# A change to a kernel

A Trainium2 kernel in Tile for eight cores. Each change is traced through the code before it is run; then its result is given, and at the end why.

## The inputs

From the reference program:

~~~python
kernel_name = 'mk_seq_preln_d1_jaxref_r8_290538'
~~~

The reference program's inputs, by name, type and shape, before any split over the cores:

~~~text
L0_attn_x: bfloat16 [4, 1024, 128]
L0_attn_wq: bfloat16 [128, 128]
L0_attn_wk: bfloat16 [128, 128]
L0_attn_wv: bfloat16 [128, 128]
L0_attn_wo: bfloat16 [128, 128]
L0_attn_bo: bfloat16 [128]
L0_ffn_router_w: bfloat16 [8, 128]
L0_ffn_w1: bfloat16 [8, 256, 128]
L0_ffn_b1: bfloat16 [8, 256]
L0_ffn_w2: bfloat16 [8, 128, 256]
L0_ffn_b2: bfloat16 [8, 128]
~~~

## The kernel

This version passes the check below.

~~~python
from concourse import mybir, bass
from concourse.replica_groups import get_cc_xor_peer_info
BF = mybir.dt.bfloat16
F32 = mybir.dt.float32
ACT = mybir.ActivationFunctionType
ALU = mybir.AluOpType
ENG = mybir.EngineType
def input_shard_spec():
    return {"L0_attn_x": (("core_a", "core_b"), None, None)}
def kernel(tc, ins, outs):
    nc = tc.nc
    out = outs[0]
    x = ins["L0_attn_x"]
    mult, add, sub, vmax, vmin = ALU.mult, ALU.add, ALU.subtract, ALU.max, ALU.min
    peh = nc.tensor.partition_id() % 2
    dvh = nc.vector.partition_id() % 2
    poh = nc.gpsimd.partition_id() % 2
    with (
        tc.sbuf_pool(name="const", bufs=1) as cp,
        tc.sbuf_pool(name="work", bufs=1) as wp,
        tc.sbuf_pool(name="gel", bufs=5) as gp,
        tc.psum_pool(name="psm", bufs=1) as pm,
    ):
        ov = out.rearrange("b s h -> (b s) h").rearrange("(r p j) h -> p r (j h)", r=8, p=128)
        every = wp.tile([128, 2, 8, 256], BF, name="every")
        ob = wp.tile([128, 2, 256], BF, name="ob")
        w1T = wp.tile([128, 16, 128], BF, name="w1T")
        w2T = wp.tile([128, 16, 128], BF, name="w2T")
        xm = wp.tile([128, 512], BF, name="xm")
        cB = wp.tile([128, 512], BF, name="cB")
        at = wp.tile([128, 512], BF, name="at")
        wT = wp.tile([128, 3, 128], BF, name="wT")
        cx = wp.tile([128, 32, 16], BF, name="cx")
        rdyn = wp.tile([128, 2], BF, name="rdyn")
        rdyn2 = wp.tile([128, 2], BF, name="rdyn2")
        order_region = tc.manual_schedule(engines={ENG.PE, ENG.DVE, ENG.Activation, ENG.Pool})
        order_region.__enter__()
        with tc.psum_pool(name="psa", bufs=1) as pa:
            xa = wp.tile([128, 8, 128], BF, name="xa")
            xv = x[0, :, :].rearrange("(g p j) h -> p g j h", g=2, j=4)
            wn = wp.tile([128, 4, 128], BF, name="wn")
            nc.sync.dma_start(out=xa[:].rearrange("p (g j) h -> p g j h", g=2), in_=xv)
            nc.scalar.dma_start(out=wn[:, 0, :], in_=ins["L0_attn_wk"][:, :])
            nc.scalar.add_instruction(mybir.InstLoadActFuncSet(
                name=nc.get_next_instruction_name(), act_func_set_id=6,
                engine=ENG.Activation, ins=[], outs=[]))
            for i, n in ((1, "wq"), (2, "wv"), (3, "wo")):
                nc.sync.dma_start(out=wn[:, i, :], in_=ins["L0_attn_" + n][:, :])
            w1n = wp.tile([128, 16, 128], BF, name="w1n")
            nc.sync.dma_start(out=w1n[:], in_=ins["L0_ffn_w1"][:, :, :].rearrange("e (q c) h -> (e q) c h", c=16))
            b1 = wp.tile([128, 16], BF, name="b1")
            nc.sync.dma_start(out=b1[:], in_=ins["L0_ffn_b1"][:, :].rearrange("e (q c) -> (e q) c", c=16))
            bo_col = wp.tile([128, 1], BF, name="bo_col")
            nc.sync.dma_start(out=bo_col[:], in_=ins["L0_attn_bo"][:].rearrange("(p o) -> p o", o=1))
            w2n = wp.tile([128, 8, 256], BF, name="w2n")
            rwn = wp.tile([128, 128], BF, name="rwn")
            nc.vector.memset(rwn[:], 0.0)
            nc.sync.dma_start(out=rwn[0:8, :], in_=ins["L0_ffn_router_w"][:, :])
            b2n = wp.tile([128, 128], BF, name="b2n")
            nc.vector.memset(b2n[:], 0.0)
            nc.sync.dma_start(out=b2n[0:8, :], in_=ins["L0_ffn_b2"][:, :])
            nc.sync.dma_start(out=w2n[:], in_=ins["L0_ffn_w2"][:, :, :].rearrange("e h f -> h e f"))
            bo_z = wp.tile([128, 128], BF, name="bo_z")
            nc.vector.memset(bo_z[:], 0.0)
            nc.sync.dma_start(out=bo_z[0:1, :], in_=ins["L0_attn_bo"][:].rearrange("(o p) -> o p", o=1))
            ones = cp.tile([128, 256], BF, name="ones")
            nc.vector.memset(ones[:], 1.0)
            mean = cp.tile([128, 1], BF, name="mean")
            nc.vector.memset(mean[:], 1.0 / 128)
            eps5 = cp.tile([128, 1], F32, name="eps5")
            nc.vector.memset(eps5[:], 1e-5)
            eps6 = cp.tile([128, 1], F32, name="eps6")
            nc.vector.memset(eps6[:], 1e-6)
            onesz = cp.tile([128, 128], BF, name="onesz")
            nc.vector.memset(onesz[:], 1.0)
            nc.vector.memset(onesz[:, 0:1], 0.0)
            ksb = wp.tile([128, 176], BF, name="ksb")
            nc.vector.memset(ksb[:], 0.0)
            e0 = cp.tile([128, 128], BF, name="e0")
            def diagm(name, off, dia, n=128, eng=None):
                t = cp.tile([n, n], BF, name=name)
                (eng or nc.gpsimd).memset(t[:], off)
                def fin():
                    nc.gpsimd.affine_select(out=t[:], in_=t[:], compare_op=ALU.not_equal, fill=dia,
                                            base=0, pattern=[[-1, n]], channel_multiplier=1)
                return t, fin
            def band(t, n, width, chan):
                nc.gpsimd.affine_select(out=t[:], in_=t[:], compare_op=ALU.is_ge, fill=0.0,
                                        base=0, pattern=[[1, n]], channel_multiplier=-chan)
                nc.gpsimd.affine_select(out=t[:], in_=t[:], compare_op=ALU.is_ge, fill=0.0,
                                        base=width - 1, pattern=[[-1, n]], channel_multiplier=chan)
            ident, f_ident = diagm("ident", 0.0, 1.0)
            f_ident()
            cen, f_cen = diagm("cen", -1.0 / 128, 127.0 / 128, eng=nc.vector)
            nident, f_nident = diagm("nident", 0.0, -1.0, eng=nc.vector)
            m16 = cp.tile([128, 16], BF, name="m16")
            nc.vector.memset(m16[:], 1.0)
            nc.vector.memset(rdyn[:, bass.ds(dvh, 1)], 0.0)
            selD = cp.tile([128, 512], BF, name="selD")
            selE = cp.tile([128, 128], BF, name="selE")
            f_cen()
            f_nident()
            nc.gpsimd.memset(rdyn2[:, bass.ds(poh, 1)], 0.0)
            nc.gpsimd.affine_select(out=m16[:], in_=m16[:], compare_op=ALU.is_ge, fill=0.0,
                                    base=0, pattern=[[-8, 16]], channel_multiplier=1)
            nc.gpsimd.affine_select(out=m16[:], in_=m16[:], compare_op=ALU.is_ge, fill=0.0,
                                    base=7, pattern=[[8, 16]], channel_multiplier=-1)
            mask = cp.tile([128, 16, 8], BF, name="mask")
            nc.gpsimd.tensor_copy(out=mask[:], in_=m16[:].unsqueeze(2).to_broadcast([128, 16, 8]))
            maskf = mask[:].rearrange("p a b -> p (a b)")
            nc.gpsimd.memset(selE[:], 1.0 / 16)
            band(selE, 128, 16, 16)
            nc.gpsimd.memset(selD[:], 1.0)
            wu = pm.tile([128, 256], F32, name="wu", tag="o1")
            def warm(n):
                for _ in range(n):
                    nc.tensor.matmul(wu[:], ones[:, 0:128], ones[:], start=True, stop=True)
            nc.tensor.matmul(wu[:, 0:128], ones[:, 0:128], ones[:, bass.ds(peh * 128, 128)], start=True, stop=True)
            warm(5)
            def nudge():
                nc.tensor.matmul(wu[:, 0:64], ones[:, 0:128], ones[:, 0:64], start=True, stop=True)
            st = wp.tile([128, 8, 6], F32, name="st")
            mv = wp.tile([128, 8, 2], F32, name="mv")
            lv = wp.tile([128, 8], F32, name="lv")
            rs = wp.tile([128, 8], F32, name="rs")
            def loc(h, j):
                return bass.ds(h * 4 + j, 1) if j < 4 else bass.ds((1 - h) * 4 + j - 4, 1)
            def stats(g):
                def ag(j):
                    nc.vector.bn_aggr(out=mv[:, j, :], in_=st[:, j, :])
                for i in range(4):
                    j = 4 * g + i
                    nc.vector.bn_stats(out=st[:, j, :], in_=xa[:, loc(dvh, j), :].rearrange("p a b -> p (a b)"))
                    if i:
                        ag(j - 1)
                ag(4 * g + 3)
            def rstd(g):
                s = slice(4 * g, 4 * g + 4)
                nc.scalar.activation(out=lv[:, s], in_=mv[:, s, 1], func=ACT.Ln, bias=eps5[:], scale=1.0)
                nc.scalar.activation(out=rs[:, s], in_=lv[:, s], func=ACT.Exp, scale=-0.5)
            xT = wp.tile([128, 2, 512], BF, name="xT")
            xTps = []
            def xtrans(g):
                t = pa.tile([128, 512], BF, name="xTp", tag=f"c{g}")
                for i in range(4):
                    nc.tensor.transpose(t[:, i * 128:(i + 1) * 128],
                                        xa[:, loc(peh, 4 * g + i), :].rearrange("p a b -> p (a b)"), ident[:])
                xTps.append(t)
            krs = []
            def kraw(g):
                kp = pa.tile([128, 4, 128], F32, name="kp", tag=f"c{2 + g}")
                for i in range(4):
                    nc.tensor.matmul(kp[:, i, :], xT[:, g, i * 128:(i + 1) * 128], wT[:, 0, :], start=True, stop=True)
                krs.append(kp)
            xs = wp.tile([128, 8, 128], BF, name="xs")
            w10 = wp.tile([128, 16], BF, name="w10")
            def xscale(g):
                h4 = poh * 4 if g == 0 else (1 - poh) * 4
                s4 = slice(4 * g, 4 * g + 4)
                nc.gpsimd.tensor_tensor(out=xs[:, s4, :], in0=xa[:, bass.ds(h4, 4), :],
                                        in1=rs[:, s4].unsqueeze(2).to_broadcast([128, 4, 128]), op=mult)
            ks = wp.tile([128, 2, 512], BF, name="ks")
            ke = wp.tile([128, 2, 512], BF, name="ke")
            kA = wp.tile([128, 8, 128], BF, name="kA")
            kB = wp.tile([128, 8, 128], BF, name="kB")
            def kscale(g):
                nc.vector.tensor_tensor(out=ks[:, g, :].rearrange("p (a b) -> p a b", a=4), in0=krs[g][:],
                                        in1=rs[:, 4 * g:4 * g + 4].unsqueeze(2).to_broadcast([128, 4, 128]), op=mult)
            def kexp(g):
                nc.scalar.activation(out=ke[:, g, :], in_=ks[:, g, :], func=ACT.Exp)
            def flat(t, g):
                return t[:, 4 * g:4 * g + 4, :].rearrange("p a b -> p (a b)")
            def krelu(g):
                nc.vector.tensor_scalar(out=flat(kB, g), in0=ks[:, g, :], scalar1=0.0, scalar2=None, op0=vmax)
            def kmin(g):
                nc.vector.tensor_scalar(out=flat(kA, g), in0=ke[:, g, :], scalar1=1.0, scalar2=None, op0=vmin)
            def gmm(g, src, first=False, last=False):
                for j in range(4 * g, 4 * g + 4):
                    f, l = first and j % 4 == 0, last and j % 4 == 3
                    nc.tensor.matmul(ksm, src[:, j, :], ones[:, 0:1], start=f, stop=l, skip_group_check=True)
                    nc.tensor.matmul(gT, xs[:, j, :], src[:, j, :], start=f, stop=l, skip_group_check=True)
            w1p = {}
            def w1trans(g, tag):
                t = pm.tile([128, 4, 128], F32, name="w1p", tag=tag)
                for i in range(4):
                    c = 4 * g + i
                    nc.tensor.matmul(t[:, i, :], w1n[:, c, :], ident[:], start=True, stop=False)
                    nc.tensor.matmul(t[:, i, :], w10[:, c:c + 1].to_broadcast([128, 128]), nident[:], start=False, stop=True)
                w1p[g] = t
            def w1evac(g):
                nc.scalar.copy(out=w1T[:, 4 * g:4 * g + 4, :], in_=w1p[g][:])
            def w2trans(g, pool, tag):
                t = pool.tile([128, 8, 128], BF, name="w2p", tag=tag)
                for i in range(8):
                    nc.tensor.transpose(t[:, i, :], w2n[:, :, 8 * g + i::16], ident[:])
                return t
            def w2evac(g, t, lo_=0, hi_=8):
                nc.vector.tensor_copy(out=w2T[:, 8 * g + lo_:8 * g + hi_, :], in_=t[:, lo_:hi_, :])
            wTp = pm.tile([128, 4, 128], BF, name="wTp", tag="o0")
            wTr = wp.tile([128, 4, 128], BF, name="wTr")
            stats(0)
            stats(1)
            nc.tensor.transpose(wTp[:, 0, :], wn[:, 0, :], ident[:])
            nc.scalar.copy(out=wTr[:, 0, :], in_=wTp[:, 0, :])
            xtrans(0)
            nudge()
            nc.scalar.copy(out=xT[:, 0, :], in_=xTps[0][:])
            wkc = pm.tile([128, 128], F32, name="wkc", tag="m0")
            nc.tensor.matmul(wkc[:], cen[:], wTr[:, 0, :], start=True, stop=True)
            nudge()
            nc.scalar.copy(out=wT[:, 0, :], in_=wkc[:])
            rstd(0)
            xscale(0)
            xtrans(1)
            nc.scalar.copy(out=xT[:, 1, :], in_=xTps[1][:])
            warm(1)
            kraw(0)
            for i in (1, 2, 3):
                nc.tensor.transpose(wTp[:, i, :], wn[:, i, :], ident[:])
            rstd(1)
            nc.scalar.copy(out=wTr[:, 1:4, :], in_=wTp[:, 1:4, :])
            nc.gpsimd.tensor_copy(out=w10[:], in_=w1n[:, :, 0])
            nc.gpsimd.tensor_tensor(out=w1n[:, :, 0], in0=b1[:], in1=w10[:], op=add)
            xscale(1)
            nc.gpsimd.memset(e0[:], 0.0)
            nc.gpsimd.memset(e0[:, 0:1], 1.0 / 128)
            band(selD, 512, 8, 8)
            hident, f_hident = diagm("hident", 0.0, 0.5)
            f_hident()
            kscale(0)
            warm(1)
            kraw(1)
            kexp(0)
            krelu(0)
            x2s = []
            for a in (0, 1):
                s = slice(a * 256, (a + 1) * 256)
                x2 = pa.tile([128, 256], F32, name="x2", tag=f"c{a}")
                nc.tensor.matmul(x2[:], cen[:], bo_col[:].to_broadcast([128, 256]), start=True, stop=False)
                nc.tensor.matmul(x2[:], cen[:], xT[:, 0, s], start=False, stop=False)
                x2s.append(x2)
            xsTp = pa.tile([128, 512], BF, name="xsTp", tag="c2")
            for j in range(4):
                nc.tensor.transpose(xsTp[:, j * 128:(j + 1) * 128], xs[:, j, :], ident[:])
            rwT = wp.tile([128, 8], BF, name="rwT")
            rwc = wp.tile([128, 2, 8], BF, name="rwc")
            rwm = wp.tile([128, 2, 8], BF, name="rwm")
            wocT = wp.tile([128, 128], BF, name="wocT")
            b2e = wp.tile([128, 128], BF, name="b2e")
            misc = pm.tile([128, 280], F32, name="misc", tag="o0")
            wqc = pm.tile([128, 2, 128], F32, name="wqc", tag="m1")
            nc.tensor.matmul(misc[:, 256:264], rwn[:], ident[:, 0:8], start=True, stop=True)
            nc.tensor.matmul(wqc[:].rearrange("p a b -> p (a b)"), cen[:],
                             wTr[:, 1:3, :].rearrange("p a b -> p (a b)"), start=True, stop=True)
            nc.scalar.copy(out=rwT[:], in_=misc[:, 256:264])
            nc.scalar.copy(out=wT[:, 1:3, :], in_=wqc[:])
            gtk = pm.tile([128, 129], F32, name="gT", tag="m0")
            gT, ksm = gtk[:, 0:128], gtk[:, 128:129]
            kscale(1)
            gmm(0, kB, first=True)
            kexp(1)
            xsT = wp.tile([128, 512], BF, name="xsT")
            nc.vector.tensor_copy(out=xsT[:], in_=xsTp[:])
            nc.tensor.matmul(misc[:, 264:272], cen[:], rwT[:], start=True, stop=True)
            w1trans(0, "o1")
            nc.scalar.copy(out=rwc[:, 0, :], in_=misc[:, 264:272])
            krelu(1)
            kmin(0)
            qps = []
            for a in (0, 1):
                qp = pa.tile([128, 256], F32, name="qp", tag=f"c{3 - a}")
                nc.tensor.matmul(qp[:], wT[:, 1, :], xsT[:, a * 256:(a + 1) * 256], start=True, stop=True)
                qps.append(qp)
            qe = wp.tile([128, 512], BF, name="qe")
            qm = wp.tile([128, 512], BF, name="qm")
            qf = wp.tile([128, 512], BF, name="qf")
            for a in (0, 1):
                s = slice(a * 256, (a + 1) * 256)
                nc.scalar.activation(out=qe[:, s], in_=qps[a][:], func=ACT.Exp)
            def qmin(a):
                s = slice(a * 256, (a + 1) * 256)
                nc.vector.tensor_scalar(out=qm[:, s], in0=qe[:, s], scalar1=1.0, scalar2=None, op0=vmin)
            def qsum(a):
                s = slice(a * 256, (a + 1) * 256)
                nc.vector.scalar_tensor_tensor(out=qf[:, s], in0=qps[a][:], scalar=0.0, in1=qm[:, s], op0=vmax, op1=add)
            gmm(1, kB)
            gmm(0, kA)
            w1evac(0)
            kmin(1)
            nc.vector.tensor_tensor(out=rwc[:, 1, :], in0=misc[:, 264:272], in1=rwc[:, 0, :], op=sub)
            gmm(1, kA, last=True)
            for i in (0, 1):
                nc.tensor.matmul(misc[:, 272:280], wn[:, 3, :], rwc[:, i, :], start=(i == 0), stop=(i == 1))
            nc.tensor.matmul(misc[:, 0:128], wn[:, 3, :], cen[:], start=True, stop=True)
            nc.tensor.matmul(misc[:, 128:256], selE[:], b2n[:], start=True, stop=True)
            nc.scalar.copy(out=wocT[:], in_=misc[:, 0:128])
            nc.scalar.copy(out=rwm[:, 0, :], in_=misc[:, 272:280])
            nc.scalar.copy(out=b2e[:], in_=misc[:, 128:256])
            w1trans(1, "o1")
            gTs = wp.tile([128, 128], BF, name="gTs")
            qmin(0)
            qsum(0)
            qmin(1)
            nc.vector.tensor_tensor(out=ksb[:, 48:64], in0=m16[:], in1=ksm.to_broadcast([128, 16]), op=mult)
            nc.vector.tensor_copy(out=gTs[:], in_=gT)
            qsum(1)
            kvp = pm.tile([128, 128], F32, name="kvp", tag="m1")
            nc.tensor.matmul(kvp[:], gTs[:], wT[:, 2, :], start=True, stop=True)
            den = pm.tile([128, 128], F32, name="den", tag="m0")
            for j in range(4):
                nc.tensor.matmul(den[:], ksb[:, 48 - 16 * j:176 - 16 * j], qf[:, j * 128:(j + 1) * 128],
                                 start=(j == 0), stop=(j == 3))
            kvb = wp.tile([128, 128], BF, name="kvb")
            nc.vector.tensor_tensor(out=kvb[:], in0=kvp[:], in1=maskf, op=mult)
            nc.vector.tensor_tensor(out=rwm[:, 1, :], in0=misc[:, 272:280], in1=rwm[:, 0, :], op=sub)
            lnd = wp.tile([128, 128], F32, name="lnd")
            rden = wp.tile([128, 128], BF, name="rden")
            nc.scalar.activation(out=lnd[:], in_=den[:], func=ACT.Ln, bias=eps6[:], scale=1.0)
            nc.scalar.activation(out=rden[:], in_=lnd[:], func=ACT.Exp, scale=-1.0)
            nums = wp.tile([128, 512], F32, name="nums")
            nps = []
            for a in (0, 1):
                num = pa.tile([128, 256], F32, name="num", tag="c2") if a == 0 else pm.tile([128, 256], F32, name="num", tag="m1")
                nc.tensor.matmul(num[:], kvb[:], qf[:, a * 256:(a + 1) * 256], start=True, stop=True)
                nps.append(num)
            w2a = w2trans(0, pm, "o0")
            nc.vector.tensor_copy(out=nums[:, 0:256], in_=nps[0][:])
            nc.scalar.copy(out=nums[:, 256:512], in_=nps[1][:])
            rdb = pa.tile([128, 512], F32, name="rdb", tag="c3")
            for j in range(4):
                nc.tensor.matmul(rdb[:, j * 128:(j + 1) * 128], selD[:, j * 128:(j + 1) * 128], rden[:], start=True, stop=True)
            w2evac(0, w2a, 0, 4)
            w1evac(1)
            w1trans(2, "m1")
            w1evac(2)
            for a in (0, 1):
                s = slice(a * 256, (a + 1) * 256)
                nc.vector.tensor_tensor(out=at[:, s], in0=rdb[:, s], in1=nums[:, s], op=mult)
            w2evac(0, w2a, 4, 8)
            sq = wp.tile([128, 512], BF, name="sq")
            hi = wp.tile([128, 512], BF, name="hi")
            lg = pm.tile([128, 4, 8], F32, name="lg", tag="m0")
            for a in (0, 1):
                s = slice(a * 256, (a + 1) * 256)
                nc.tensor.matmul(x2s[a][:], wocT[:], at[:, s], start=False, stop=True)
                nc.scalar.activation(out=sq[:, s], in_=x2s[a][:], func=ACT.Square)
                nc.vector.tensor_copy(out=hi[:, s], in_=x2s[a][:])
                nc.gpsimd.memset(hi[0:1, s], 1.0)
            for j in range(4):
                sj = slice(j * 128, (j + 1) * 128)
                for i in (0, 1):
                    nc.tensor.matmul(lg[:, j, 0:8], bo_col[:].to_broadcast([128, 128]), rwc[:, i, :], start=(i == 0), stop=False)
                    nc.tensor.matmul(lg[:, j, 0:8], xT[:, 0, sj], rwc[:, i, :], start=False, stop=False)
                    nc.tensor.matmul(lg[:, j, 0:8], at[:, sj], rwm[:, i, :], start=False, stop=(i == 1))
            ops = {}
            def opinit(qs, tag):
                n = 128 * len(qs)
                op = pm.tile([128, n], F32, name="op", tag=tag)
                nc.tensor.matmul(op[:], ident[:], xa[:, bass.ds(peh * 4 + qs[0], len(qs)), :].rearrange("p a b -> p (a b)"),
                                 start=True, stop=False, skip_group_check=True)
                nc.tensor.matmul(op[:], ones[:, 0:128], bo_z[:].unsqueeze(1).to_broadcast([128, len(qs), 128]),
                                 start=False, stop=False, skip_group_check=True)
                for i, q in enumerate(qs):
                    ops[q] = op[:, i * 128:(i + 1) * 128]
                    nc.tensor.matmul(ops[q], at[:, q * 128:(q + 1) * 128], wTr[:, 3, :], start=False, stop=False, skip_group_check=True)
                return op
            lv2 = wp.tile([128, 4], F32, name="lv2")
            r2 = wp.tile([128, 4], F32, name="r2")
            vr = pm.tile([128, 4], F32, name="vr", tag="m1")
            for j in range(4):
                nc.tensor.matmul(vr[:, j:j + 1], sq[:, j * 128:(j + 1) * 128], mean[:], start=True, stop=True)
            nc.scalar.activation(out=lv2[:], in_=vr[:], func=ACT.Ln, bias=eps5[:], scale=1.0)
            nc.scalar.activation(out=r2[:], in_=lv2[:], func=ACT.Exp, scale=-0.5)
            nc.scalar.add_instruction(mybir.InstLoadActFuncSet(
                name=nc.get_next_instruction_name(), act_func_set_id=10,
                engine=ENG.Activation, ins=[], outs=[]))
            w1trans(3, "o1")
            w2b = w2trans(1, pm, "o0")
            dg = wp.tile([128, 4, 128], BF, name="dg")
            ls = wp.tile([128, 4, 8], F32, name="ls")
            mx = wp.tile([128, 4, 8], F32, name="mx")
            ms = wp.tile([128, 4], F32, name="ms")
            gsel = wp.tile([128, 4, 8], F32, name="gsel")
            lz = wp.tile([128, 4, 8], F32, name="lz")
            th = wp.tile([128, 4, 8], F32, name="th")
            for j in range(4):
                nc.vector.max(out=mx[:, j, :], in_=lg[:, j, :])
            nc.vector.tensor_tensor(out=gsel[:], in0=lg[:], in1=mx[:, :, 1:2].to_broadcast([128, 4, 8]), op=ALU.is_ge)
            nc.vector.tensor_tensor(out=ms[:], in0=mx[:, :, 0], in1=mx[:, :, 1], op=add)
            nc.vector.tensor_scalar(out=dg[:, 0, :], in0=ident[:], scalar1=r2[:, 0:1], scalar2=None, op0=mult)
            nc.vector.tensor_scalar(out=dg[:, 1, :], in0=ident[:], scalar1=r2[:, 1:2], scalar2=None, op0=mult)
            nc.vector.scalar_tensor_tensor(out=ls[:], in0=lg[:], scalar=2.0,
                                           in1=ms[:].unsqueeze(2).to_broadcast([128, 4, 8]), op0=mult, op1=sub)
            def router_th():
                nc.vector.tensor_tensor(out=lz[:], in0=ls[:], in1=r2[:].unsqueeze(2).to_broadcast([128, 4, 8]), op=mult)
                nc.scalar.activation(out=th[:], in_=lz[:], func=ACT.Tanh, scale=0.5)
            def router_tail(a):
                s2 = slice(2 * a, 2 * a + 2)
                nc.vector.scalar_tensor_tensor(
                    out=cx[:, 16 * a:16 * a + 16, :],
                    in0=th[:, s2, :].rearrange("p a b -> p (a b)").unsqueeze(2).to_broadcast([128, 16, 16]),
                    scalar=1.0,
                    in1=gsel[:, s2, :].rearrange("p a b -> p (a b)").unsqueeze(2).to_broadcast([128, 16, 16]),
                    op0=add, op1=mult)
            def router_cb(a):
                cBp = pm.tile([128, 256], F32, name="cBp", tag="m1")
                for i in (0, 1):
                    j = 2 * a + i
                    nc.tensor.matmul(cBp[:, i * 128:(i + 1) * 128],
                                     cx[:, 8 * j:8 * j + 8, :].rearrange("p a b -> p (a b)"), hident[:],
                                     start=True, stop=True)
                return cBp
            def router_ev(a, cBp):
                nc.vector.tensor_copy(out=cB[:, a * 256:(a + 1) * 256], in_=cBp[:])
            def dgm(j):
                nc.vector.tensor_scalar(out=dg[:, j, :], in0=ident[:], scalar1=r2[:, j:j + 1], scalar2=None, op0=mult)
            def rbm(rb, js):
                n = 128 * len(js)
                nc.tensor.matmul(rb[:, 0:n], e0[:], ones[:, 0:n], start=True, stop=False, skip_group_check=True)
                for i, j in enumerate(js):
                    nc.tensor.matmul(rb[:, i * 128:(i + 1) * 128], onesz[:], dg[:, j, :], start=False,
                                     stop=(i == len(js) - 1), skip_group_check=True)
            def xmm(rb, js):
                n = 128 * len(js)
                s = slice(128 * js[0], 128 * js[0] + n)
                nc.vector.tensor_tensor(out=xm[:, s], in0=rb[:, 0:n], in1=hi[:, s], op=mult)
            rb0 = pa.tile([128, 256], F32, name="rb0", tag="c3")
            rb1 = pm.tile([128, 128], F32, name="rb1", tag="m1")
            rbm(rb0, (0,))
            rbm(rb1, (1,))
            xmm(rb0, (0,))
            xmm(rb1, (1,))
            router_th()
        with tc.psum_pool(name="psh", bufs=2, reuse_waits="tile") as ph:
            hps = {}
            def fill(i):
                qd, hh = order[i]
                hp = ph.tile([128, 8, 128], F32, name="hp", tag="hp")
                for c in range(8):
                    nc.tensor.matmul(hp[:, c, :], w1T[:, 8 * hh + c, :], xm[:, qd * 128:(qd + 1) * 128], start=True, stop=True)
                hps[i] = hp
            def opb2(qs):
                for q in qs:
                    nc.tensor.matmul(ops[q], cB[:, q * 128:(q + 1) * 128], b2e[:], start=False, stop=False, skip_group_check=True)
            ges, gss = {}, {}
            def gelu(i, p=(0, 8)):
                if p[0] == 0:
                    ges[i] = gp.tile([128, 8, 128], BF, name="ge_")
                nc.scalar.activation(out=ges[i][:, p[0]:p[1], :], in_=hps[i][:, p[0]:p[1], :], func=ACT.Gelu)
            def scale(i, p, eng):
                qd = order[i][0]
                if p[0] == 0:
                    gss[i] = gp.tile([128, 8, 128], BF, name="gs")
                n = p[1] - p[0]
                eng.tensor_tensor(out=gss[i][:, p[0]:p[1], :], in0=ges[i][:, p[0]:p[1], :],
                                  in1=cB[:, qd * 128:(qd + 1) * 128].unsqueeze(1).to_broadcast([128, n, 128]), op=mult)
            def scales(i):
                scale(i, (0, 6), nc.vector)
                scale(i, (6, 8), nc.gpsimd)
            def down(i, p=(0, 8)):
                qd, hh = order[i]
                for c in range(*p):
                    nc.tensor.matmul(ops[qd], gss[i][:, c, :], w2T[:, 8 * hh + c, :], start=False,
                                     stop=(hh == 1 and c == 7), skip_group_check=True)
            order = [(0, 0), (1, 0), (0, 1), (1, 1), (2, 0), (2, 1), (3, 0), (3, 1)]
            fill(0)
            gelu(0, (0, 4))
            gelu(0, (4, 8))
            nc.vector.tensor_copy(out=w1T[:, 12:16, :], in_=w1p[3][:])
            fill(1)
            gelu(1)
            router_tail(0)
            cBp = {}
            cBp[0] = router_cb(0)
            dgm(2)
            dgm(3)
            router_ev(0, cBp[0])
            op01 = opinit((0, 1), "o1")
            fill(2)
            gelu(2)
            scales(0)
            rb2 = pm.tile([128, 256], F32, name="rb2", tag="m1")
            rbm(rb2, (2, 3))
            xmm(rb2, (2, 3))
            down(0)
            scales(1)
            w2evac(1, w2b)
            fill(3)
            gelu(3)
            router_tail(1)
            down(1)
            opb2((0, 1))
            scales(2)
            cBp[1] = router_cb(1)
            router_ev(1, cBp[1])
            fill(4)
            gelu(4)
            down(2)
            scales(3)
            fill(5)
            gelu(5)
            opinit((2,), "o0")
            opinit((3,), "m0")
            down(3, (0, 4))
            scales(4)
            fill(6)
            gelu(6)
            down(3, (4, 8))
            nc.vector.tensor_copy(out=ob[:, 0, :], in_=op01[:])
            opb2((2, 3))
            down(4, (0, 4))
            scales(5)
            fill(7)
            gelu(7, (0, 4))
            gelu(7, (4, 8))
            down(4, (4, 8))
            down(5)
            scales(6)
            scale(7, (0, 4), nc.vector)
            nc.scalar.copy(out=ob[:, 1, 0:128], in_=ops[2])
            down(6)
            scale(7, (4, 6), nc.vector)
            scale(7, (6, 8), nc.vector)
            down(7)
            nc.vector.tensor_copy(out=ob[:, 1, 128:256], in_=ops[3])
        order_region.__exit__(None, None, None)
        with tc.collective(replica_groups=[list(range(8))], shared_outs=[every[:]], sems=4) as cc:
            for arm in tc.SwitchCoreId([ENG.Pool, ENG.SP], n=128):
                r = arm.logical % 8
                base = arm.logical - r
                def nsem(ranks):
                    return sum(bin(get_cc_xor_peer_info(base + k, k).peer_dma_mask).count("1") for k in ranks)
                if r == 0:
                    cc.wait_entry_barrier(synchronizes=[every[:]])
                    nc.sync.dma_start(out=ov[:, 0, 0:256], in_=ob[:, 0, :])
                    cc.wait_inc(cc.sems[0], nsem(range(1, 8)), acquire=[every[:, 0]])
                    nc.sync.dma_start(out=ov[:, 1:8, 0:256], in_=every[:, 0, 1:8, :])
                    nc.sync.dma_start(out=ov[:, 0, 256:512], in_=ob[:, 1, :])
                    cc.wait_inc(cc.sems[1], nsem(range(1, 8)), acquire=[every[:, 1, :, 0:128]])
                    cc.wait_inc(cc.sems[2], nsem((2, 4, 6)), acquire=[every[:, 1, 2:8:2, 128:256]])
                    nc.sync.dma_start(out=ov[:, 2:8:2, 256:512], in_=every[:, 1, 2:8:2, :])
                    cc.wait_inc(cc.sems[3], nsem((1, 3, 5, 7)), acquire=[every[:, 1, 1:8:2, 128:256]])
                    nc.sync.dma_start(out=ov[:, 1:8:2, 256:512], in_=every[:, 1, 1:8:2, :])
                else:
                    info = get_cc_xor_peer_info(arm.logical, r)
                    for sem, a, lo_, hi_ in ((0, 0, 0, 256), (1, 1, 0, 128), (2 + r % 2, 1, 128, 256)):
                        cc.remote_dma(every[:, a, r, lo_:hi_], ob[:, a, lo_:hi_], remote_sem=cc.sems[sem], pid=info.peer_pid,
                                      routing_id=info.peer_routing_id, dma_engine_mask=info.peer_dma_mask)
~~~

## The check

Each version is built for the chip and then run in the instruction-level simulator with its race detector on. The run must end, and the outputs must be finite and agree with the reference within bounds. A version can fail by a data race, a semaphore race, a deadlock, NaN or inf, wrong values, a read of memory that it has not written, or a refusal by the build. The simulator fills memory that was never written with NaN and refuses most reads of bytes that still belong to an earlier tile. Tile gives a tile its slot at its first write; tiles of one tag take their slots in the order in which the code first writes them, while other ready work may be reordered; a deadlock over slots is found when the kernel is built.

## Change 1, to the kernel above

~~~diff
--- before.py
+++ after.py
@@ -36,10 +36,11 @@
         order_region = tc.manual_schedule(engines={ENG.PE, ENG.DVE, ENG.Activation, ENG.Pool})
         order_region.__enter__()
         with tc.psum_pool(name="psa", bufs=1) as pa:
-            xa = wp.tile([128, 8, 128], BF, name="xa")
+            xq = [wp.tile([128, 4, 128], BF, name=f"xq{k}") for k in (0, 1)]
             xv = x[0, :, :].rearrange("(g p j) h -> p g j h", g=2, j=4)
             wn = wp.tile([128, 4, 128], BF, name="wn")
-            nc.sync.dma_start(out=xa[:].rearrange("p (g j) h -> p g j h", g=2), in_=xv)
+            for k in (0, 1):
+                nc.sync.dma_start(out=xq[k][:].rearrange("p (g j) h -> p g j h", g=2), in_=xv[:, :, 2 * k:2 * k + 2, :])
             nc.scalar.dma_start(out=wn[:, 0, :], in_=ins["L0_attn_wk"][:, :])
             nc.scalar.add_instruction(mybir.InstLoadActFuncSet(
                 name=nc.get_next_instruction_name(), act_func_set_id=6,
@@ -116,21 +117,22 @@
                 for _ in range(n):
                     nc.tensor.matmul(wu[:], ones[:, 0:128], ones[:], start=True, stop=True)
             nc.tensor.matmul(wu[:, 0:128], ones[:, 0:128], ones[:, bass.ds(peh * 128, 128)], start=True, stop=True)
-            warm(5)
+            warm(2)
             def nudge():
                 nc.tensor.matmul(wu[:, 0:64], ones[:, 0:128], ones[:, 0:64], start=True, stop=True)
             st = wp.tile([128, 8, 6], F32, name="st")
             mv = wp.tile([128, 8, 2], F32, name="mv")
             lv = wp.tile([128, 8], F32, name="lv")
             rs = wp.tile([128, 8], F32, name="rs")
-            def loc(h, j):
-                return bass.ds(h * 4 + j, 1) if j < 4 else bass.ds((1 - h) * 4 + j - 4, 1)
+            def loc(h, t):
+                g = h if t < 4 else 1 - h
+                return xq[(t % 4) // 2][:, bass.ds(g * 2 + t % 2, 1), :].rearrange("p a b -> p (a b)")
             def stats(g):
                 def ag(j):
                     nc.vector.bn_aggr(out=mv[:, j, :], in_=st[:, j, :])
                 for i in range(4):
                     j = 4 * g + i
-                    nc.vector.bn_stats(out=st[:, j, :], in_=xa[:, loc(dvh, j), :].rearrange("p a b -> p (a b)"))
+                    nc.vector.bn_stats(out=st[:, j, :], in_=loc(dvh, j))
                     if i:
                         ag(j - 1)
                 ag(4 * g + 3)
@@ -140,12 +142,11 @@
                 nc.scalar.activation(out=rs[:, s], in_=lv[:, s], func=ACT.Exp, scale=-0.5)
             xT = wp.tile([128, 2, 512], BF, name="xT")
             xTps = []
-            def xtrans(g):
-                t = pa.tile([128, 512], BF, name="xTp", tag=f"c{g}")
-                for i in range(4):
-                    nc.tensor.transpose(t[:, i * 128:(i + 1) * 128],
-                                        xa[:, loc(peh, 4 * g + i), :].rearrange("p a b -> p (a b)"), ident[:])
-                xTps.append(t)
+            def xtrans(g, tiles):
+                if len(xTps) == g:
+                    xTps.append(pa.tile([128, 512], BF, name="xTp", tag=f"c{g}"))
+                for i in tiles:
+                    nc.tensor.transpose(xTps[g][:, i * 128:(i + 1) * 128], loc(peh, 4 * g + i), ident[:])
             krs = []
             def kraw(g):
                 kp = pa.tile([128, 4, 128], F32, name="kp", tag=f"c{2 + g}")
@@ -155,10 +156,11 @@
             xs = wp.tile([128, 8, 128], BF, name="xs")
             w10 = wp.tile([128, 16], BF, name="w10")
             def xscale(g):
-                h4 = poh * 4 if g == 0 else (1 - poh) * 4
-                s4 = slice(4 * g, 4 * g + 4)
-                nc.gpsimd.tensor_tensor(out=xs[:, s4, :], in0=xa[:, bass.ds(h4, 4), :],
-                                        in1=rs[:, s4].unsqueeze(2).to_broadcast([128, 4, 128]), op=mult)
+                h2 = poh * 2 if g == 0 else (1 - poh) * 2
+                for k in (0, 1):
+                    s2 = slice(4 * g + 2 * k, 4 * g + 2 * k + 2)
+                    nc.gpsimd.tensor_tensor(out=xs[:, s2, :], in0=xq[k][:, bass.ds(h2, 2), :],
+                                            in1=rs[:, s2].unsqueeze(2).to_broadcast([128, 2, 128]), op=mult)
             ks = wp.tile([128, 2, 512], BF, name="ks")
             ke = wp.tile([128, 2, 512], BF, name="ke")
             kA = wp.tile([128, 8, 128], BF, name="kA")
@@ -180,13 +182,14 @@
                     nc.tensor.matmul(ksm, src[:, j, :], ones[:, 0:1], start=f, stop=l, skip_group_check=True)
                     nc.tensor.matmul(gT, xs[:, j, :], src[:, j, :], start=f, stop=l, skip_group_check=True)
             w1p = {}
-            def w1trans(g, tag):
-                t = pm.tile([128, 4, 128], F32, name="w1p", tag=tag)
-                for i in range(4):
+            def w1trans(g, tag, tiles=range(4)):
+                if g not in w1p:
+                    w1p[g] = pm.tile([128, 4, 128], F32, name="w1p", tag=tag)
+                t = w1p[g]
+                for i in tiles:
                     c = 4 * g + i
                     nc.tensor.matmul(t[:, i, :], w1n[:, c, :], ident[:], start=True, stop=False)
                     nc.tensor.matmul(t[:, i, :], w10[:, c:c + 1].to_broadcast([128, 128]), nident[:], start=False, stop=True)
-                w1p[g] = t
             def w1evac(g):
                 nc.scalar.copy(out=w1T[:, 4 * g:4 * g + 4, :], in_=w1p[g][:])
             def w2trans(g, pool, tag):
@@ -200,20 +203,21 @@
             wTr = wp.tile([128, 4, 128], BF, name="wTr")
             stats(0)
             stats(1)
+            xtrans(0, (0, 1))
+            warm(1)
             nc.tensor.transpose(wTp[:, 0, :], wn[:, 0, :], ident[:])
             nc.scalar.copy(out=wTr[:, 0, :], in_=wTp[:, 0, :])
-            xtrans(0)
-            nudge()
+            xtrans(0, (2, 3))
+            warm(1)
             nc.scalar.copy(out=xT[:, 0, :], in_=xTps[0][:])
             wkc = pm.tile([128, 128], F32, name="wkc", tag="m0")
             nc.tensor.matmul(wkc[:], cen[:], wTr[:, 0, :], start=True, stop=True)
-            nudge()
             nc.scalar.copy(out=wT[:, 0, :], in_=wkc[:])
             rstd(0)
             xscale(0)
-            xtrans(1)
+            xtrans(1, range(4))
             nc.scalar.copy(out=xT[:, 1, :], in_=xTps[1][:])
-            warm(1)
+            nudge()
             kraw(0)
             for i in (1, 2, 3):
                 nc.tensor.transpose(wTp[:, i, :], wn[:, i, :], ident[:])
@@ -262,7 +266,7 @@
             xsT = wp.tile([128, 512], BF, name="xsT")
             nc.vector.tensor_copy(out=xsT[:], in_=xsTp[:])
             nc.tensor.matmul(misc[:, 264:272], cen[:], rwT[:], start=True, stop=True)
-            w1trans(0, "o1")
+            w1trans(0, "o1", range(3))
             nc.scalar.copy(out=rwc[:, 0, :], in_=misc[:, 264:272])
             krelu(1)
             kmin(0)
@@ -285,7 +289,6 @@
                 nc.vector.scalar_tensor_tensor(out=qf[:, s], in0=qps[a][:], scalar=0.0, in1=qm[:, s], op0=vmax, op1=add)
             gmm(1, kB)
             gmm(0, kA)
-            w1evac(0)
             kmin(1)
             nc.vector.tensor_tensor(out=rwc[:, 1, :], in0=misc[:, 264:272], in1=rwc[:, 0, :], op=sub)
             gmm(1, kA, last=True)
@@ -296,7 +299,8 @@
             nc.scalar.copy(out=wocT[:], in_=misc[:, 0:128])
             nc.scalar.copy(out=rwm[:, 0, :], in_=misc[:, 272:280])
             nc.scalar.copy(out=b2e[:], in_=misc[:, 128:256])
-            w1trans(1, "o1")
+            w1trans(0, "o1", (3,))
+            w1evac(0)
             gTs = wp.tile([128, 128], BF, name="gTs")
             qmin(0)
             qsum(0)
@@ -323,16 +327,15 @@
                 num = pa.tile([128, 256], F32, name="num", tag="c2") if a == 0 else pm.tile([128, 256], F32, name="num", tag="m1")
                 nc.tensor.matmul(num[:], kvb[:], qf[:, a * 256:(a + 1) * 256], start=True, stop=True)
                 nps.append(num)
-            w2a = w2trans(0, pm, "o0")
+            w1trans(1, "o0")
             nc.vector.tensor_copy(out=nums[:, 0:256], in_=nps[0][:])
             nc.scalar.copy(out=nums[:, 256:512], in_=nps[1][:])
             rdb = pa.tile([128, 512], F32, name="rdb", tag="c3")
             for j in range(4):
                 nc.tensor.matmul(rdb[:, j * 128:(j + 1) * 128], selD[:, j * 128:(j + 1) * 128], rden[:], start=True, stop=True)
+            w1evac(1)
+            w2a = w2trans(0, pm, "o1")
             w2evac(0, w2a, 0, 4)
-            w1evac(1)
-            w1trans(2, "m1")
-            w1evac(2)
             for a in (0, 1):
                 s = slice(a * 256, (a + 1) * 256)
                 nc.vector.tensor_tensor(out=at[:, s], in0=rdb[:, s], in1=nums[:, s], op=mult)
@@ -356,7 +359,7 @@
             def opinit(qs, tag):
                 n = 128 * len(qs)
                 op = pm.tile([128, n], F32, name="op", tag=tag)
-                nc.tensor.matmul(op[:], ident[:], xa[:, bass.ds(peh * 4 + qs[0], len(qs)), :].rearrange("p a b -> p (a b)"),
+                nc.tensor.matmul(op[:], ident[:], xq[qs[0] // 2][:, bass.ds(peh * 2 + qs[0] % 2, len(qs)), :].rearrange("p a b -> p (a b)"),
                                  start=True, stop=False, skip_group_check=True)
                 nc.tensor.matmul(op[:], ones[:, 0:128], bo_z[:].unsqueeze(1).to_broadcast([128, len(qs), 128]),
                                  start=False, stop=False, skip_group_check=True)
@@ -364,9 +367,11 @@
                     ops[q] = op[:, i * 128:(i + 1) * 128]
                     nc.tensor.matmul(ops[q], at[:, q * 128:(q + 1) * 128], wTr[:, 3, :], start=False, stop=False, skip_group_check=True)
                 return op
+            w1trans(2, "m1")
+            w1evac(2)
             lv2 = wp.tile([128, 4], F32, name="lv2")
             r2 = wp.tile([128, 4], F32, name="r2")
-            vr = pm.tile([128, 4], F32, name="vr", tag="m1")
+            vr = pa.tile([128, 4], F32, name="vr", tag="c2")
             for j in range(4):
                 nc.tensor.matmul(vr[:, j:j + 1], sq[:, j * 128:(j + 1) * 128], mean[:], start=True, stop=True)
             nc.scalar.activation(out=lv2[:], in_=vr[:], func=ACT.Ln, bias=eps5[:], scale=1.0)
@@ -374,8 +379,7 @@
             nc.scalar.add_instruction(mybir.InstLoadActFuncSet(
                 name=nc.get_next_instruction_name(), act_func_set_id=10,
                 engine=ENG.Activation, ins=[], outs=[]))
-            w1trans(3, "o1")
-            w2b = w2trans(1, pm, "o0")
+            w1trans(3, "o0")
             dg = wp.tile([128, 4, 128], BF, name="dg")
             ls = wp.tile([128, 4, 8], F32, name="ls")
             mx = wp.tile([128, 4, 8], F32, name="mx")
@@ -385,12 +389,6 @@
             th = wp.tile([128, 4, 8], F32, name="th")
             for j in range(4):
                 nc.vector.max(out=mx[:, j, :], in_=lg[:, j, :])
-            nc.vector.tensor_tensor(out=gsel[:], in0=lg[:], in1=mx[:, :, 1:2].to_broadcast([128, 4, 8]), op=ALU.is_ge)
-            nc.vector.tensor_tensor(out=ms[:], in0=mx[:, :, 0], in1=mx[:, :, 1], op=add)
-            nc.vector.tensor_scalar(out=dg[:, 0, :], in0=ident[:], scalar1=r2[:, 0:1], scalar2=None, op0=mult)
-            nc.vector.tensor_scalar(out=dg[:, 1, :], in0=ident[:], scalar1=r2[:, 1:2], scalar2=None, op0=mult)
-            nc.vector.scalar_tensor_tensor(out=ls[:], in0=lg[:], scalar=2.0,
-                                           in1=ms[:].unsqueeze(2).to_broadcast([128, 4, 8]), op0=mult, op1=sub)
             def router_th():
                 nc.vector.tensor_tensor(out=lz[:], in0=ls[:], in1=r2[:].unsqueeze(2).to_broadcast([128, 4, 8]), op=mult)
                 nc.scalar.activation(out=th[:], in_=lz[:], func=ACT.Tanh, scale=0.5)
@@ -414,9 +412,9 @@
                 nc.vector.tensor_copy(out=cB[:, a * 256:(a + 1) * 256], in_=cBp[:])
             def dgm(j):
                 nc.vector.tensor_scalar(out=dg[:, j, :], in0=ident[:], scalar1=r2[:, j:j + 1], scalar2=None, op0=mult)
+            def rbe(rb, n):
+                nc.tensor.matmul(rb[:, 0:n], e0[:], ones[:, 0:n], start=True, stop=False, skip_group_check=True)
             def rbm(rb, js):
-                n = 128 * len(js)
-                nc.tensor.matmul(rb[:, 0:n], e0[:], ones[:, 0:n], start=True, stop=False, skip_group_check=True)
                 for i, j in enumerate(js):
                     nc.tensor.matmul(rb[:, i * 128:(i + 1) * 128], onesz[:], dg[:, j, :], start=False,
                                      stop=(i == len(js) - 1), skip_group_check=True)
@@ -426,19 +424,28 @@
                 nc.vector.tensor_tensor(out=xm[:, s], in0=rb[:, 0:n], in1=hi[:, s], op=mult)
             rb0 = pa.tile([128, 256], F32, name="rb0", tag="c3")
             rb1 = pm.tile([128, 128], F32, name="rb1", tag="m1")
+            rbe(rb0, 128)
+            rbe(rb1, 128)
+            dgm(0)
             rbm(rb0, (0,))
+            dgm(1)
             rbm(rb1, (1,))
+            nc.vector.tensor_tensor(out=gsel[:], in0=lg[:], in1=mx[:, :, 1:2].to_broadcast([128, 4, 8]), op=ALU.is_ge)
             xmm(rb0, (0,))
             xmm(rb1, (1,))
+            nc.vector.tensor_tensor(out=ms[:], in0=mx[:, :, 0], in1=mx[:, :, 1], op=add)
+            nc.vector.scalar_tensor_tensor(out=ls[:], in0=lg[:], scalar=2.0,
+                                           in1=ms[:].unsqueeze(2).to_broadcast([128, 4, 8]), op0=mult, op1=sub)
             router_th()
+            w2b = w2trans(1, pm, "o1")
         with tc.psum_pool(name="psh", bufs=2, reuse_waits="tile") as ph:
             hps = {}
-            def fill(i):
+            def fill(i, p=(0, 8)):
                 qd, hh = order[i]
-                hp = ph.tile([128, 8, 128], F32, name="hp", tag="hp")
-                for c in range(8):
-                    nc.tensor.matmul(hp[:, c, :], w1T[:, 8 * hh + c, :], xm[:, qd * 128:(qd + 1) * 128], start=True, stop=True)
-                hps[i] = hp
+                if p[0] == 0:
+                    hps[i] = ph.tile([128, 8, 128], F32, name="hp", tag="hp")
+                for c in range(*p):
+                    nc.tensor.matmul(hps[i][:, c, :], w1T[:, 8 * hh + c, :], xm[:, qd * 128:(qd + 1) * 128], start=True, stop=True)
             def opb2(qs):
                 for q in qs:
                     nc.tensor.matmul(ops[q], cB[:, q * 128:(q + 1) * 128], b2e[:], start=False, stop=False, skip_group_check=True)
@@ -463,8 +470,9 @@
                     nc.tensor.matmul(ops[qd], gss[i][:, c, :], w2T[:, 8 * hh + c, :], start=False,
                                      stop=(hh == 1 and c == 7), skip_group_check=True)
             order = [(0, 0), (1, 0), (0, 1), (1, 1), (2, 0), (2, 1), (3, 0), (3, 1)]
-            fill(0)
+            fill(0, (0, 4))
             gelu(0, (0, 4))
+            fill(0, (4, 8))
             gelu(0, (4, 8))
             nc.vector.tensor_copy(out=w1T[:, 12:16, :], in_=w1p[3][:])
             fill(1)
@@ -475,7 +483,7 @@
             dgm(2)
             dgm(3)
             router_ev(0, cBp[0])
-            op01 = opinit((0, 1), "o1")
+            op01 = opinit((0, 1), "o0")
             fill(2)
             gelu(2)
             scales(0)
@@ -484,10 +492,10 @@
             xmm(rb2, (2, 3))
             down(0)
             scales(1)
+            router_tail(1)
             w2evac(1, w2b)
             fill(3)
             gelu(3)
-            router_tail(1)
             down(1)
             opb2((0, 1))
             scales(2)
@@ -499,7 +507,7 @@
             scales(3)
             fill(5)
             gelu(5)
-            opinit((2,), "o0")
+            opinit((2,), "o1")
             opinit((3,), "m0")
             down(3, (0, 4))
             scales(4)
@@ -510,8 +518,9 @@
             opb2((2, 3))
             down(4, (0, 4))
             scales(5)
-            fill(7)
+            fill(7, (0, 4))
             gelu(7, (0, 4))
+            fill(7, (4, 8))
             gelu(7, (4, 8))
             down(4, (4, 8))
             down(5)
@@ -522,9 +531,9 @@
             scale(7, (4, 6), nc.vector)
             scale(7, (6, 8), nc.vector)
             down(7)
-            nc.vector.tensor_copy(out=ob[:, 1, 128:256], in_=ops[3])
+            nc.scalar.copy(out=ob[:, 1, 128:256], in_=ops[3])
         order_region.__exit__(None, None, None)
-        with tc.collective(replica_groups=[list(range(8))], shared_outs=[every[:]], sems=4) as cc:
+        with tc.collective(replica_groups=[list(range(8))], shared_outs=[every[:]], sems=5) as cc:
             for arm in tc.SwitchCoreId([ENG.Pool, ENG.SP], n=128):
                 r = arm.logical % 8
                 base = arm.logical - r
@@ -537,12 +546,11 @@
                     nc.sync.dma_start(out=ov[:, 1:8, 0:256], in_=every[:, 0, 1:8, :])
                     nc.sync.dma_start(out=ov[:, 0, 256:512], in_=ob[:, 1, :])
                     cc.wait_inc(cc.sems[1], nsem(range(1, 8)), acquire=[every[:, 1, :, 0:128]])
-                    cc.wait_inc(cc.sems[2], nsem((2, 4, 6)), acquire=[every[:, 1, 2:8:2, 128:256]])
-                    nc.sync.dma_start(out=ov[:, 2:8:2, 256:512], in_=every[:, 1, 2:8:2, :])
-                    cc.wait_inc(cc.sems[3], nsem((1, 3, 5, 7)), acquire=[every[:, 1, 1:8:2, 128:256]])
-                    nc.sync.dma_start(out=ov[:, 1:8:2, 256:512], in_=every[:, 1, 1:8:2, :])
+                    for k, (r0, r1) in enumerate(((1, 3), (3, 6), (6, 8))):
+                        cc.wait_inc(cc.sems[2 + k], nsem(range(r0, r1)), acquire=[every[:, 1, r0:r1, 128:256]])
+                        nc.sync.dma_start(out=ov[:, r0:r1, 256:512], in_=every[:, 1, r0:r1, :])
                 else:
                     info = get_cc_xor_peer_info(arm.logical, r)
-                    for sem, a, lo_, hi_ in ((0, 0, 0, 256), (1, 1, 0, 128), (2 + r % 2, 1, 128, 256)):
+                    for sem, a, lo_, hi_ in ((0, 0, 0, 256), (1, 1, 0, 128), (2 + r // 3, 1, 128, 256)):
                         cc.remote_dma(every[:, a, r, lo_:hi_], ob[:, a, lo_:hi_], remote_sem=cc.sems[sem], pid=info.peer_pid,
                                       routing_id=info.peer_routing_id, dma_engine_mask=info.peer_dma_mask)
~~~

### Trace

1. Hunks in order.
- `xa` becomes `xq[0]`, `xq[1]`, each [128,4,128] BF, loaded by two DMAs of `xv[:, :, 2k:2k+2, :]`.
- `warm(5)` becomes `warm(2)`; `loc` and `stats` index `xq`.
- `xtrans(g, tiles)` may fill c0/c1 in parts; `xscale` becomes two Pool operations per g.
- `w1trans` takes `tiles` and keeps its tile in `w1p`.
- The start of the x path is reordered; `nudge`/`warm` move.
- `w1trans(0)` is split into 3+1 tiles, with `w1evac(0)` after the second part.
- `w1trans(1)` moves to o0, `w2a` to o1, `w1trans(2)`/`w1evac(2)` move later, and `vr` goes to pa c2.
- `w1trans(3)` goes to o0; `w2b` goes to o1, later.
- The `gsel`, `ms`, `ls`, `dg` lines move. `rbm` loses its e0 matmul, which becomes `rbe`; `rbe(rb0,128)` and `rbe(rb1,128)` are added.
- `fill` gains a range; 0 and 7 are split.
- `op01` goes to o0, op2 to o1; `router_tail(1)` moves earlier; the last `ob` copy goes to Activation.
- Five semaphores; the last column block is grouped by `r // 3`.

2. Does `xq` hold the same tokens? The source has g, p, j, h; tile k holds j=2k,2k+1 at free index `g*2 + j%2`. `loc(h,0)` gives xq[0] index 2h; `loc(h,3)` gives xq[1] index 2h+1; `loc(h,6)` gives xq[1] index (1-h)*2. `xscale(0)`, k=1, writes xs 2:4 from xq[1] at poh*2. All match the old h*4+j. For `opinit`, (0,1) reads xq[0] at peh*2, length 2; (2,) reads xq[1] at peh*2; (3,) reads it at peh*2+1. Both DMAs write each tile in full before any read. Total bytes are unchanged.

3. Do split transposes and splits of `w1trans` damage a bank? `xtrans(0,(0,1))` then `(2,3)` write disjoint quarters of c0, and these BF transposes accumulate nothing. In `w1trans(0,...,(3,))` the start clears the o1 bank's bits, but quarters 0 to 2 have finished both their matmuls; the data remain, since the Trainium skill (PSUM page) says `first_mm` clears bits and not data. `w1evac(0)` follows all four. This closes.

4. Can the changed tag order make a cycle?
- o1: wu, w1p0, w2a, w2b, op2. wu's last write is the `warm(1)` before `kraw(1)`. w1p0 is freed by `w1evac(0)`, placed on Activation before the Ln of `den`; w2a by the two DVE `w2evac(0,...)` calls; w2b by `w2evac(1)`, before `opinit((2,), "o1")`.
- o0: wTp, misc, w1p1, w1p3, op01. misc's last reader is DVE `rwm[:,1,:]`, which needs only finished misc matmuls and `rwm[:,0,:]`. w1p1 is freed by `w1evac(1)`; w1p3 by the DVE copy to `w1T[:, 12:16, :]`, ahead of `op01` and not dependent on it.
- m1: wqc, kvp, num1, w1p2, rb1, cBp0, rb2, cBp1. num1 is freed by Activation's nums copy. `w1evac(2)` precedes the Ln on `vr`, and PE issues w1p2 before `vr`.
- c2: kp0, xsTp, qp1, num0, vr; num0 is read by the DVE nums copy long before.
- c3: kp1, qp0, rdb, rb0; rdb is freed by the `at` products.
Every release sits earlier on its queue than anything waiting for the next tile. No cycle.

5. DVE order near the router: max, dgm(0), dgm(1), gsel, xmm, xmm, ms, ls, lz. `gsel` and `ms` have mx; `ls` has ms; `lz` has ls and r2; `th` follows. `router_tail(1)` before `w2evac(1)` reads th and gsel, both written. Closed.

6. Who now starts each `rb` accumulation? Old `rbm` opened with `nc.tensor.matmul(rb[:, 0:n], e0[:], ones[:, 0:n], start=True, ...)`. New `rbm` has only `start=False` matmuls. For rb0: `rbe(rb0, 128)`, then columns 0:128; xmm reads 0:128. For rb1: `rbe(rb1, 128)`, then the same. Third caller: `rb2 = pm.tile([128, 256], F32, name="rb2", tag="m1")`, `rbm(rb2, (2, 3))`, `xmm(rb2, (2, 3))`. Is there an `rbe(rb2, 256)`? The two hunks around it are `-475,7 +483,7` and `-484,10 +492,10`; both carry offset 8, so the two lines between are unchanged and nothing was inserted. No such call exists.

7. What does rb2 then hold? The preceding m1 tile is cBp0. Its two matmuls each have `start=True`: the first sets columns 0:128; the second clears the bank's bits and sets 128:256. By the PSUM page of the Trainium skill, a matmul without `first_mm` overwrites where the bit is clear and adds where it is set, and engine reads change no bits. So rb2 columns 0:128 become onesz·dg without the e0 term, while columns 128:256 become that plus the old cBp values. Under any narrower clearing of bits, columns 0:128 would carry stale cBp values too.

8. Does it matter? `e0` puts 1/128 in column 0, so e0ᵀ·ones gives row 0 the value 1; `onesz[:, 0:1]` is zero, so row 0 otherwise gets nothing. `hi[0:1, s]` is 1, making xm row 0 the constant that carries `b1 + ...` from `w1n[:, :, 0]`. Without e0, tokens of quarter 2 have row 0 equal to 0. In quarter 3, r2 is increased by a router weight (cBp is half of (tanh+1) times the selection, between 0 and 1) on the partitions of the chosen experts, and row 0 is a stale weight. `xm[:, 256:512]` feeds fills 4 to 7, hence output quarters 2 and 3 on every core. All values are finite.

9. Could it appear as another class first? The slot is ordered: rbm's first write waits for `router_ev(0)`'s read, so no race. xmm reads bytes that rbm wrote, so its read is of the tile's own data. The add itself takes in cBp's bytes through the written bits; a simulator that counts that as a read of an earlier tile would refuse there. The groups carry `skip_group_check=True`, so the printed lines show no group-check refusal.

10. Remaining places. `fill(0,(0,4))` writes 4·128·4 = 2048 bytes, one bank; `gelu(0,(0,4))` reads that bank while the second half fills the other. `fill(7)` is the same. `nc.scalar.copy` of `ops[3]` follows down(7); an Activation read of PSUM into BF SBUF is legal. Semaphores: r=1,2 give 2; r=3,4,5 give 3; r=6,7 give 4; the waits use ranges (1,3), (3,6), (6,8), with matching columns and rows. Five semaphores have indices 0 to 4. Closed.

11. Weighing: one fault, certain on every schedule, is the missing start and bias row of rb2. The build and synchronisation should hold, and the output for half the token tiles should be finite but wrong. A refusal of the stale accumulation is second. A small feed-forward share beside the residual could hide it within the bounds, which is less likely.

Verdict before the run: it gives wrong values (chance of passing: 7 in 100).

### Result

The version read memory that it had not written, or went out of bounds.

~~~text
concourse.bass_interp.WorkerFailure: Worker process crashed during simulation: 1 (exit code 1), 2 (exit code 1), 3 (exit code 1), 4 (exit code 1), 5 (exit code 1), 6 (exit code 1), 7 (exit code 1), 8 (exit code 1)
Worker 1 raised RuntimeError: Attempt to read data for psum tensor rb2_588 (id: 36) accessed memory that's potentially conflicting with
- cBp_563 (line 404, id: 33)
(The other workers' errors are in this exception's `raised`, and on stderr.)
~~~

## Trying a fix

Step 6 found this fault: rbm(rb2, (2, 3)) has no rbe before it. Step 7 names cBp as the m1 tile before rb2, and step 9 the refusal. The message's rb2_588 (id 36) is that tile and cBp_563 (id 33) the old one whose bytes the first start=False matmul would add to. One rbe over 256 columns supplies the start.

~~~diff
--- before.py
+++ after.py
@@ -489,4 +489,5 @@
             scales(0)
             rb2 = pm.tile([128, 256], F32, name="rb2", tag="m1")
+            rbe(rb2, 256)
             rbm(rb2, (2, 3))
             xmm(rb2, (2, 3))
~~~

The added matmul starts rb2 over all 256 columns, clears the written bits of the bank and gives row 0 its constant, so the four products of rbm add to fresh data, as before the change. It waits, like the old one, for router_ev(0), which sits earlier on the vector queue. The other two rbm calls have their rbe. What remains is a second fault hidden so far, in the moved tags, the split fills or the five semaphores; none shows in the trace. Chance of passing: 87 in 100.

The patched version passed the check.

The run confirms that `rbe(rb2, 256)` cures the fault; the patched version was not run on a chip. Nothing of the change is given up, and `rb0` and `rb1` already have their call. The moved tags and split fills passed only together. Two details are false. "the first start=False matmul would add to": j=2 overwrites cleared columns 0:128, and j=3 adds. "the four products of rbm": `(2, 3)` gives two matmuls.

## Why change 1 failed

Two rules decide the case. A matmul without `first_mm` adds where the written bit is set and overwrites where it is clear (the Trainium skill's PSUM page). Most reads of an earlier tile's bytes are refused (the check's text). Before the change, `rbm` opened each group itself. A chip would raise no error (not run): by that page, both quarters lose the constant of row 0, and quarter 3 also adds stale `cBp` values.

The trace in hindsight. Steps 6 to 8 found the cause, and the patched version bears them out. The slip is in step 9, carried into step 11: "a simulator that counts that as a read of an earlier tile would refuse there" was left as an alternative, and wrong values were ranked first. The statement of the check already says that the simulator "refuses most reads of bytes that still belong to an earlier tile", and step 7 had shown that the later matmul adds onto `cBp`'s columns. Joining the two makes a refusal before any output is compared likely.

The semaphore and fill checks in step 10 recount correctly.

To carry over. When a helper's `start=True` matmul is moved into a separate function, check every caller of the old helper, later phases included. A `start=False` matmul onto a reused PSUM slot whose bits are still set from the earlier tile, and whose bytes still belong to that tile, reads that tile's bytes, and this simulator refuses that before values are compared.
